# Context convolution mixing layer followed by a routed top-4 expert feed-forward

A Trainium2 kernel in raw Bass, and a series of changes to it. Each change is traced through the code, then its result is given.

The kernel convolves pairwise products of the context with Toeplitz matrices on the tensor engine, contracts the result with the queries, adds it to x, normalises, and runs a shared expert and sixteen routed experts over two groups of four batches. Each engine has its own instruction stream, and counting semaphores order the streams. For group 0 the work goes in four blocks: `first_block` sums terms and takes statistics on the vector engine, `h_block` transposes normalised rows into `acc[k % 2]`, `h_hi_block` copies them into `hhi` on the scalar engine, and `h_lo_block` writes the remainder into `hlo` and increments `s_hl`. The tensor engine forms router logits and expert products from the `hhi` and `hlo` parts. `sum_logits`, `scores` and `combine` turn the logits into expert weights, and the expert loops follow for each group.

## The inputs

The reference program's inputs, by name, type and shape:

~~~text
x: float32 [8, 128, 256]
ctx_2048: float32 [8, 128, 256]
L0_xattn_ssm_kernel: float32 [16, 256]
L0_xattn_D: float32 [16]
L0_ffn_router_w: float32 [16, 256]
L0_ffn_router_bias: float32 [16]
L0_ffn_expert_gate_w: float32 [16, 128, 256]
L0_ffn_expert_up_w: float32 [16, 128, 256]
L0_ffn_expert_down_w: float32 [16, 256, 128]
L0_ffn_shared_gate_w: float32 [128, 256]
L0_ffn_shared_up_w: float32 [128, 256]
L0_ffn_shared_down_w: float32 [256, 128]
~~~

## The kernel

This version passes the check below. Parts that the changes do not touch are left out, as marked.

~~~python
from contextlib import ExitStack
import concourse.bass as bass
from concourse import mybir
from concourse.alu_op_type import AluOpType as ALU
F32 = mybir.dt.float32
F32R = mybir.dt.float32r
ACT = mybir.ActivationFunctionType
AX_X = mybir.AxisListType.X
P = 128
B = 8
L = 256
CH = L // P
HEADS = 16
HD = 8
PAIRS = HD * (HD + 1) // 2
E = 16
TOPK = 4
F = 128
WE = 6 * P
GU = 4 * P
GROUPS = [4, 4]
NG = len(GROUPS)
NBM = max(GROUPS)
B0 = [sum(GROUPS[:g]) for g in range(NG)]
STEPS = E + 1
HB = 4
BLOCKS = HEADS // HB
POOL_TERMS = 3
WARM_UP = 37
KVJ = 2
KV0 = 4
BC = HB * HD
ROWS = (STEPS - 2) // 3
LOOP_E = 3
AFTER = 2 + LOOP_E * BLOCKS
RING = 3
NTM = NBM * P
TOKEN_HALVES = (slice(0, NTM // 2), slice(NTM // 2, NTM))
R_LAST = (NG * STEPS - 1) % RING
EPS = 1e-5
SENT = -3.0e38
TAKEN = -1.0e38
SCW = E + TOPK
PAIR_AT = [sum(HD - e for e in range(d)) for d in range(HD)]
def build(nc, kpad, dskip, d_rows, ctx_t, x_nat, x_t, w_all, router_t, bias_rows, out_t):
    with ExitStack() as ctx:
        def sb(name, shape, dt=F32):
            return ctx.enter_context(nc.sbuf_tensor(name, shape, dt))
        def sem(name):
            return ctx.enter_context(nc.semaphore(name))
# ... lines 51 to 57 left out
        W = NBM * CH * PAIRS
        ZW = NBM * CH * BC
        kv = sb("kv", [P, 2, HB, W])
        Y = sb("Y", [P, 2, HB, W])
        Z = sb("Z", [P, 2, HD, ZW])
# ... lines 63 to 100 left out
        acc = [ctx.enter_context(nc.psum_tensor(f"acc{c}", [P, 512], F32)) for c in range(CH)]
        G = ctx.enter_context(nc.psum_tensor("G", [P, 512], F32))
        U = ctx.enter_context(nc.psum_tensor("U", [P, 512], F32))
        CB = ctx.enter_context(nc.psum_tensor("CB", [P, 512], F32))
        C = [ctx.enter_context(nc.psum_tensor(f"C{i}", [P, 512], F32)) for i in range(3)]
        cw_dram = nc.dram_tensor("combine_rows", (NG, E, NTM), F32, kind="Internal")
        toep_dram = nc.dram_tensor("toep_rows", (HEADS, P + L), F32, kind="Internal")
# ... lines 108 to 184 left out
        def gsl(g):
            return slice(B0[g] * CH, (B0[g] + GROUPS[g]) * CH)
        def lncols(i):
            return (4 * i, NBM) if i < 2 else (6 + i, 1) if i < 6 else (12, NBM)
        def wcols(s, first, n):
            return wraw[:, bass.ds(s * WE + first, n)]
        def toeplitz_rows(rows, h0, h1):
            return bass.AP(rows.tensor, rows.offset + h0 * (P + L) + 1, [[1, P], [P + L, h1 - h0], [1, L]])
        toep_h = toep[:, :].rearrange("p (h l) -> p h l", h=HEADS)
        d_diag = Z[:, 1, 0:2, :].rearrange("p e (h n) -> p (e h) n", n=P)
        def conv_bank(h):
            return (C[0], C[1], C[2], CB)[h]
        def routed_bank(g):
            return G if g else C[1]
        def routed_up_bank(g):
            return U if g else C[0]
        def idle_bank(h):
            return (CB, U)[h % 2]
        def xn_bank(k):
            return (G, U, C[1], C[2])[k]
        def x1_row(b):
            return C[b // 2][:, (b % 2) * L:(b % 2 + 1) * L]
        CW0 = 2 * E
        cw_rows = xnat[CW0:CW0 + E, B - 2:B, :].rearrange("p b l -> p (b l)")
        def cw_all(r):
            return xnat[:, 2 * r:2 * r + 2, :].rearrange("p b l -> p (b l)")
        x1_first = x1T[:, gsl(0), :].rearrange("p (k c) n -> p k c n", c=CH)
        def result_part(t, g, c):
            return t[:, gsl(g), :].rearrange("p (a c) n -> p c a n", c=CH)[:, c]
        def query_half(g, a):
            return qT[:, gsl(g), :].rearrange("p (a c) n -> p a (c n)", a=2)[:, a, :]
        TERMS = [(d, d, 0, d) for d in range(HD)] + [(d, HD - d, d, 0) for d in range(1, HD)]
        def terms(tt, g, k, buf, first, last):
            y = Y[:, buf].rearrange("p h (c n) -> p h c n", n=PAIRS)
            q = qT[:, gsl(g), bass.ds(k * BC, BC)].rearrange("p c (h i) -> p h c i", i=HD)
            z = Z[:, buf].rearrange("p e (c h j) -> p e h c j", h=HB, j=HD)
            for d, e, qi, zj in TERMS[first:last]:
                ins = tt(z[:, e, :, :, zj:zj + HD - d], y[:, :, :, PAIR_AT[d]:PAIR_AT[d] + HD - d],
                         q[:, :, :, qi:qi + HD - d], ALU.mult)
            return ins
        @block.sync
        def _(sp):
            sp.dma_start(xnat[:, 0:NBM, :], x_nat[0:NBM].rearrange("b p l -> p b l")).then_inc(s_x[0], 16)
            sp.dma_start(ctxT[:, gsl(0), :], ctx_t[:, gsl(0), :]).then_inc(s_ctx[0], 16)
            sp.dma_start(toep_h[:, 0:HB, :], toeplitz_rows(kpad, 0, HB)).then_inc(s_toep0, 16)
            sp.dma_start(xnat[:, NBM:B, :], x_nat[NBM:B].rearrange("b p l -> p b l")).then_inc(s_x[1], 16)
            sp.wait_ge(s_kd, 1)
            sp.dma_start(kdram, krow[:, :]).then_inc(s_kout, 16)
# ... lines 233 to 241 left out
            def combine_row(g, e, r):
                row = cw_dram.ap()[g, bass.ds(e, 1), :].to_broadcast([P, NTM])
                sp.dma_start(cw_all(r), row).then_inc(s_cw[r], 16)
# ... lines 245 to 267 left out
        def _(pool):
            tt = nc.gpsimd.tensor_tensor
            def rsqrt(i):
                pool.wait_ge(s_var, i + 1)
                c, n = lncols(i)
                tt(rstd[:, c:c + n], veps[:, c:c + n], mhalf[:, 0:n], ALU.pow).then_inc(s_rstd, 1)
            def kv_block(g, k, buf, first=0, last=HD):
                x = ctxT[:, gsl(g), bass.ds(k * BC, BC)].rearrange("p c (h i) -> p h c i", i=HD)
                dst = kv[:, buf, :, :].rearrange("p h (c n) -> p h c n", n=PAIRS)
                for d in range(first, last):
                    ins = tt(dst[:, :, :, PAIR_AT[d]:PAIR_AT[d] + HD - d], x[:, :, :, 0:HD - d],
                             x[:, :, :, d:HD], ALU.mult)
                if last == HD:
                    ins.then_inc(s_kv, 1)
            def pool_terms(k):
                pool.wait_ge(s_y, HB * (k + 1))
                if k >= 2:
                    pool.wait_ge(s_xsum, k - 1)
                terms(tt, 0, k, k % 2, HD, HD + POOL_TERMS).then_inc(s_pterms, 1)
            def add_half(k):
                pool.wait_ge(s_terms, k + 1)
                pool.wait_ge(s_pterms, k)
                z = Z[:, k % 2]
                tt(z[:, 0:2, :], z[:, 0:2, :], z[:, 4:6, :], ALU.add).then_inc(s_zp, 1)
            def gate_up_lo(n, r, s):
                pool.wait_ge(s_wgh, n + 1)
                tt(wlo[:, r, 0:GU], wcols(s, 0, GU), whi[:, r, 0:GU].bitcast(F32), ALU.subtract).then_inc(s_wgl, 1)
            def act_lo(g, n, r):
                pool.wait_ge(s_ah, n + 1)
                nt = GROUPS[g] * P
                tt(alo[:, r, 0:nt], av[:, r, 0:nt], ahi[:, r, 0:nt].bitcast(F32), ALU.subtract).then_inc(s_al, 1)
# ... lines 299 to 337 left out
            for g in range(NG):
# ... lines 339 to 342 left out
                def lo_parts(n, n_at, s):
                    gate_up_lo(n + 2, (n_at + 2) % RING, s + 2)
                    act_lo(g, n, n_at % RING)
                def turn(k, rest, first):
                    for j in range(LOOP_E):
                        n = n0 + 2 + j
                        lo_parts(k * LOOP_E + n, n, k * LOOP_E + (2 + j))
                        if rest and j == 0:
                            kv_block(g + 1, k + 1, 0, first=KVJ)
                        if first and j == 2:
                            pool.wait_ge(s_conv, k * HB + HB * (BLOCKS + 2))
                            kv_block(g + 1, k + 2, 0, last=KVJ)
# ... lines 355 to 358 left out
                with pool.Fori(0, BLOCKS - 2) as k:
                    turn(k, nxt, nxt)
                turn(BLOCKS - 2, nxt, False)
                turn(BLOCKS - 1, False, False)
                for s in range(AFTER, STEPS):
                    n = n0 + s
# ... lines 365 to 371 left out
        def _(act):
            def normalise(i, dst, src):
                act.wait_ge(s_nb, i + 1)
                c, n = lncols(i)
                for b in range(n):
                    ins = nc.scalar.activation(dst(b), src(b), ACT.Identity, bias=nbias[:, c + b:c + b + 1],
                                               scale=rstd[:, c + b:c + b + 1])
                ins.then_inc(s_norm, 1)
            def query_rows(g):
                act.wait_ge(s_x[g], 16)
                act.wait_ge(s_nb, g + 1)
                if g:
                    act.wait_ge(s_qtp, 2 * g)
                c, n = lncols(g)
                for b in range(n):
                    ins = nc.scalar.activation(hn[:, b, :], xnat[:, B0[g] + b, :], ACT.Identity,
                                               bias=nbias[:, c + b:c + b + 1], scale=rstd[:, c + b:c + b + 1])
                    if b % 2:
                        ins.then_inc(s_qn, 1)
            def queries(g):
                act.wait_ge(s_qtp, 2 * g + 1)
                ins = nc.scalar.copy(query_half(g, 0), acc[0][:, :])
                if g:
                    act.wait_ge(s_qtp, 2 * g + 2)
                    ins = nc.scalar.copy(query_half(g, 1), acc[1][:, :])
                ins.then_inc(s_q, 1)
            def evacuate(g, k, buf, bank, first=0, last=HB):
                for h in range(first, last):
                    act.wait_ge(s_conv, k * HB + (HB * BLOCKS * g + h + 1))
                    nc.scalar.copy(Y[:, buf, h, :], bank(h)[:, 0:W]).then_inc(s_y, 1)
            def squares(g, k, buf):
                x = ctxT[:, gsl(g), k * BC:(k + 1) * BC].rearrange("p c (h i) -> p h c i", i=HD)
                dst = kv[:, buf, :, :].rearrange("p h (c n) -> p h c n", n=PAIRS)
                nc.scalar.activation(dst[:, :, :, 0:HD], x, ACT.Square).then_inc(s_sq, 1)
            def gate_up_hi(r, s):
                nc.scalar.copy(whi[:, r, 0:GU], wcols(s, 0, GU)).then_inc(s_wgh, 1)
            def down_hi(r, s):
                nc.scalar.copy(whi[:, r, GU:WE], wcols(s, GU, WE - GU)).then_inc(s_wdh, 1)
            def silu(g, n, bank=G):
                act.wait_ge(s_g, n + 1)
                nt = GROUPS[g] * P
                nc.scalar.activation(sg[:, 0:nt], bank[:, 0:nt], ACT.Silu).then_inc(s_silu, 1)
            def act_hi(g, n, r):
                act.wait_ge(s_a, n + 1)
                nt = GROUPS[g] * P
                nc.scalar.copy(ahi[:, r, 0:nt], av[:, r, 0:nt]).then_inc(s_ah, 1)
            def x1_block(k):
                act.wait_ge(s_xsum, k + 1)
                nc.scalar.copy(x1_first[:, k], xn_bank(k)[:, L:2 * L].rearrange("p (c n) -> p c n", c=CH)).then_inc(s_x1f, 1)
            def norm_block(k):
                normalise(2 + k, lambda b: hn[:, 0, :], lambda b: xn_bank(k)[:, 0:L])
            def h_hi_block(k):
                act.wait_ge(s_htp, k + 1)
                nc.scalar.copy(hhi[:, 0, :, k * P:(k + 1) * P],
                               acc[k % 2][:, 0:L].rearrange("p (c n) -> p c n", c=CH)).then_inc(s_hh, 1)
            def scores(g):
                act.wait_ge(s_lsum, g + 1)
                nc.scalar.activation(score[:, :, :], logits[:, :, :], ACT.Sigmoid).then_inc(s_sc, 1)
            def combine_in_place(g):
                act.wait_ge(s_ctp, g + 1)
                if g:
                    act.wait_ge(s_cst, 16 * g)
                nc.scalar.copy(cw_rows, C[2][CW0:CW0 + E, :]).then_inc(s_cwt, 1)
                nc.scalar.copy(combT[:, :], C[2][:, :]).then_inc(s_comb, 1)
            act.dma_start(dcol[:, :], d_rows).then_inc(s_dcol, 16)
            act.dma_start(krow[:, :], kpad).then_inc(s_k, 16)
            act.dma_start(drow[:, :], dskip).then_inc(s_k, 16)
            act.dma_start(rraw[:, :], router_t).then_inc(s_router, 16)
            act.dma_start(bias[:, :], bias_rows).then_inc(s_bias, 16)
            act.wait_ge(s_const, 1)
            nc.scalar.copy(act_scratch[:, :], mhalf[:, :])
            act.wait_ge(s_ctx[0], 16)
            squares(0, 0, 0)
            squares(0, 1, 1)
            query_rows(0)
            act.wait_ge(s_router, 16)
            nc.scalar.copy(router_w[:, :, 0:E], rraw[:, :].rearrange("p (c e) -> p c e", c=CH)).then_inc(s_rhi, 1)
            queries(0)
            evacuate(0, 0, 0, conv_bank)
# ... lines 451 to 485 left out
            for g in range(NG):
# ... lines 487 to 513 left out
                with act.Fori(0, BLOCKS - 1) as k:
                    turn(k, nxt)
                turn(BLOCKS - 1, False)
                for s in range(AFTER, STEPS):
                    n = n0 + s
# ... lines 519 to 527 left out
                    if nxt and s == 15:
                        act.wait_ge(s_htp, BLOCKS + 1)
                        nc.scalar.copy(hhi[:, 1, 0, :], C[2][:, :]).then_inc(s_hh, 1)
                        nc.scalar.copy(hhi[:, 1, 1, :], C[0][:, :]).then_inc(s_hh, 1)
                if nxt:
                    scores(g + 1)
            for i, t in enumerate(TOKEN_HALVES):
                act.wait_ge(s_a_last, i + 1)
                nc.scalar.copy(ahi[:, R_LAST, t], av[:, R_LAST, t]).then_inc(s_ah_last, 1)
        @block.vector
        def _(dve):
            tt = nc.vector.tensor_tensor
            chain = [0]
            def link(ins):
                chain[0] += 1
                ins.then_inc(s_chain, 1)
                dve.wait_ge(s_chain, chain[0])
            def statistics(i, rows):
                c, n = lncols(i)
                for b in range(n):
                    ins = nc.vector.bn_stats(stats[:, b, :], rows(b))
                link(ins)
                for b in range(n):
                    ins = nc.vector.bn_aggr(mv[:, c + b, :], stats[:, b, :])
                link(ins)
                nc.vector.tensor_scalar(veps[:, c:c + n], mv[:, c:c + n, 1], EPS, None,
                                        ALU.add).then_inc(s_var, 1)
            def did(ins):
                chain[0] += 1
                ins.then_inc(s_chain, 1)
                return chain[0]
            def norm_bias(i):
                dve.wait_ge(s_rstd, i + 1)
                c, n = lncols(i)
                nc.vector.scalar_tensor_tensor(out=nbias[:, c:c + n], in0=mv[:, c:c + n, 0], scalar=-1.0,
                                               in1=rstd[:, c:c + n], op0=ALU.mult, op1=ALU.mult).then_inc(s_nb, 1)
            def add_to_x(g, k, buf):
                z = Z[:, buf, 0, :].rearrange("p (b c n) -> p b c n", c=CH, n=BC)
                if g == 0:
                    x = x1_first[:, k].rearrange("p c (b n) -> p c b n", n=BC)
                    z = z.rearrange("p b c n -> p c b n")
                else:
                    x = x1T[:, gsl(g), bass.ds(k * BC, BC)].rearrange("p (b c) n -> p b c n", c=CH)
                tt(x, x, z, ALU.add).then_inc(s_x1, 1)
            def first_terms(k):
                dve.wait_ge(s_y, HB * (k + 1))
                if k >= 2:
                    dve.wait_ge(s_xsum, k - 1)
                if k == 0:
                    ins = terms(tt, 0, k, k % 2, 0, len(TERMS))
                else:
                    terms(tt, 0, k, k % 2, 0, HD)
                    ins = terms(tt, 0, k, k % 2, HD + POOL_TERMS, len(TERMS))
                ins.then_inc(s_terms, 1)
            def first_block(k):
                z = Z[:, k % 2]
                c, _ = lncols(2 + k - 1)
                if k < BLOCKS:
                    first_terms(k)
                if k >= 1:
                    dve.wait_ge(s_xn, k)
                    seen = did(nc.vector.bn_stats(stats[:, 0, :], xn_bank(k - 1)[:, 0:L]))
                if k >= 2:
                    h_lo_block(k - 2)
                if k >= 1:
                    dve.wait_ge(s_chain, seen)
                    seen = did(nc.vector.bn_aggr(mv[:, c, :], stats[:, 0, :]))
                if k < BLOCKS:
                    dve.wait_ge(s_terms, k + 1)
                    if k == 0:
                        four = did(tt(z[:, 0:4, :], z[:, 0:4, :], z[:, 4:8, :], ALU.add))
                    else:
                        dve.wait_ge(s_pterms, k)
                        four = did(tt(z[:, 2:4, :], z[:, 2:4, :], z[:, 6:8, :], ALU.add))
                if k >= 1:
                    dve.wait_ge(s_chain, seen)
                    nc.vector.tensor_scalar(veps[:, c:c + 1], mv[:, c:c + 1, 1], EPS, None, ALU.add).then_inc(s_var, 1)
                if k < BLOCKS:
                    if k >= 1:
                        dve.wait_ge(s_zp, k)
                    dve.wait_ge(s_chain, four)
                    tt(z[:, 0:2, :], z[:, 0:2, :], z[:, 2:4, :], ALU.add).then_inc(s_two, 1)
                if k >= 1:
                    norm_bias(2 + k - 1)
                if k == BLOCKS - 1:
                    dve.wait_ge(s_two, BLOCKS)
                    link(tt(z[:, 0, :], z[:, 0, :], z[:, 1, :], ALU.add))
                    add_to_x(0, k, k % 2)
            def next_terms(g, k, first, last):
                return terms(tt, g, k, 0, first, last)
            def next_sums(g, k):
                z = Z[:, 0]
                for i, half in enumerate((4, 2, 1)):
                    if i == 0:
                        dve.wait_ge(s_terms, k + (BLOCKS * g + 1))
                    else:
                        dve.wait_ge(s_sum, 3 * k + (3 * BLOCKS * (g - 1) + i))
                    tt(z[:, 0:half, :], z[:, 0:half, :], z[:, half:2 * half, :], ALU.add).then_inc(s_sum, 1)
                dve.wait_ge(s_sum, 3 * k + (3 * BLOCKS * (g - 1) + 3))
                add_to_x(g, k, 0)
            def down_lo(n, r, s):
                dve.wait_ge(s_wdh, n + 1)
                tt(wlo[:, r, GU:WE], wcols(s, GU, WE - GU), whi[:, r, GU:WE].bitcast(F32),
                   ALU.subtract).then_inc(s_wdl, 1)
            def activations(g, n, r, at, uses=None, last=False, up_bank=U):
                nt = GROUPS[g] * P
                dve.wait_ge(s_silu, n + 1)
                gate = sg
                if at is not None:
                    if uses is None:
                        dve.wait_ge(s_spr, g + 1)
                        weights = CB[:, 0:nt]
                    else:
                        dve.wait_ge(s_cw[r], uses)
                        weights = cw_all(r)[:, 0:nt]
                    tt(tw[:, 0:nt], sg[:, 0:nt], weights, ALU.mult).then_inc(s_t, 1)
                    dve.wait_ge(s_t, at + 1)
                    gate = tw
                dve.wait_ge(s_u, n + 1)
                if last:
                    for t in TOKEN_HALVES:
                        tt(av[:, r, t], gate[:, t], up_bank[:, t], ALU.mult).then_inc(s_a_last, 1)
                else:
                    tt(av[:, r, 0:nt], gate[:, 0:nt], up_bank[:, 0:nt], ALU.mult).then_inc(s_a, 1)
            def loaded(g, s):
                return 16 * (ROWS * g + (s - 2) // RING + 1)
            def h_lo_block(k):
                dve.wait_ge(s_hh, k + 1)
                tt(hlo[:, 0, :, k * P:(k + 1) * P], acc[k % 2][:, 0:L].rearrange("p (c n) -> p c n", c=CH),
                   hhi[:, 0, :, k * P:(k + 1) * P].bitcast(F32), ALU.subtract).then_inc(s_hl, 1)
            def sum_logits(g, bank):
                dve.wait_ge(s_lg, g + 1)
                parts = bank[:, 0:NBM * 2 * E].rearrange("p (b i e) -> p b i e", i=2, e=E)
                link(nc.vector.tensor_copy(logits[:, :, :], parts[:, :, 0, :]))
                tt(logits[:, :, :], logits[:, :, :], parts[:, :, 1, :], ALU.add).then_inc(s_lsum, 1)
            def combine(g):
                n = GROUPS[g]
                dve.wait_ge(s_sc, g + 1)
                dve.wait_ge(s_cinit, 2)
                link(tt(choice[:, 0:n, 0:E], score[:, 0:n, :],
                        bias[:, :].unsqueeze(1).to_broadcast([P, n, E]), ALU.add))
                for b in range(n):
                    ins = nc.vector.max(top[:, b, :], choice[:, b, 0:E])
                link(ins)
                link(nc.vector.memset(top[:, 0:n, TOPK:8], SENT))
                for b in range(n):
                    ins = nc.vector.match_replace(out=left[:, b, :], in_to_replace=top[:, b, :],
                                                  in_values=choice[:, b, :], imm_value=TAKEN)
                link(ins)
                link(tt(chosen[:, 0:n, :], choice[:, 0:n, 0:E], left[:, 0:n, 0:E], ALU.not_equal))
                link(tt(wts[:, 0:n, :], score[:, 0:n, :], chosen[:, 0:n, :], ALU.mult))
                summed = did(nc.vector.tensor_reduce(tot[:, 0:n], wts[:, 0:n, :], AX_X, ALU.add))
                activations(g, g * STEPS, g * STEPS % RING, None)
                dve.wait_ge(s_chain, summed)
                link(nc.vector.tensor_scalar(tot[:, 0:n], tot[:, 0:n], 1e-20, None, ALU.add))
                link(nc.vector.reciprocal(tinv[:, 0:n], tot[:, 0:n]))
                whole = comb[:, 0:n, CW0:CW0 + E].bitcast(F32)
                link(tt(whole, wts[:, 0:n, :], tinv[:, 0:n].unsqueeze(2).to_broadcast([P, n, E]), ALU.mult))
                link(nc.vector.tensor_copy(comb[:, 0:n, 0:E], whole))
                tt(comb[:, 0:n, E:2 * E], whole, comb[:, 0:n, 0:E].bitcast(F32),
                   ALU.subtract).then_inc(s_cx, 1)
            def result(g):
                for c in range(CH):
                    dve.wait_ge(s_acc, CH * g + c + 1)
                    if g == 0:
                        x = x1_first[:, :, c, :]
                        y = acc[c][:, :].rearrange("p (k n) -> p k n", k=BLOCKS)
                    else:
                        x = x1T[:, gsl(g), :].rearrange("p (b c) n -> p c b n", c=CH)[:, c]
                        y = acc[c][:, :].rearrange("p (b n) -> p b n", n=P)
                    tt(x, y, x, ALU.add).then_inc(s_res, 1)
            nc.vector.memset(comb[:, :, :].bitcast(F32), 0.0).then_inc(s_cinit, 1)
            nc.vector.memset(choice[:, :, :], SENT).then_inc(s_cinit, 1)
            dve.wait_ge(s_x[0], 16)
            statistics(0, lambda b: xnat[:, b, :])
            dve.wait_ge(s_dcol, 16)
            dve.wait_ge(s_const, 1)
            tt(d_diag, flip[:, :].unsqueeze(1).to_broadcast([P, HB, P]),
               dcol[:, 0:HB].unsqueeze(2).to_broadcast([P, HB, P]), ALU.mult).then_inc(s_ddiag, 1)
            dve.wait_ge(s_ctx[0], 16)
            x = ctxT[:, gsl(0), 0:BC].rearrange("p c (h i) -> p h c i", i=HD)
            dst = kv[:, 0, :, :].rearrange("p h (c n) -> p h c n", n=PAIRS)
            for d in range(1, KV0):
                ins = tt(dst[:, :, :, PAIR_AT[d]:PAIR_AT[d] + HD - d], x[:, :, :, 0:HD - d], x[:, :, :, d:HD], ALU.mult)
                if d == 1:
                    dve.wait_ge(s_k, 32)
# ... lines 714 to 716 left out
            dve.wait_ge(s_toep0, 16)
            dve.wait_ge(s_ddiag, 1)
            tt(toep_h[:, 0:HB, 0:P], toep_h[:, 0:HB, 0:P], d_diag, ALU.add).then_inc(s_tdiag, 1)
            dve.wait_ge(s_x[1], 16)
            statistics(1, lambda b: xnat[:, NBM + b, :])
            dve.wait_ge(s_rhi, 1)
            tt(router_w[:, :, E:2 * E], rraw[:, :].rearrange("p (c e) -> p c e", c=CH),
               router_w[:, :, 0:E].bitcast(F32), ALU.subtract).then_inc(s_rlo, 1)
            dve.wait_ge(s_qtp, 2)
            nc.vector.tensor_copy(query_half(0, 1), acc[1][:, :]).then_inc(s_q1, 1)
            norm_bias(1)
            dve.wait_ge(s_q1, 1)
            dve.wait_ge(s_q, 1)
            dve.wait_ge(s_xT[0], 16)
            for k in range(BLOCKS + 1):
                first_block(k)
            dve.wait_ge(s_w[0], 16)
            down_lo(0, 0, 0)
            h_lo_block(BLOCKS - 1)
            dve.wait_ge(s_bias, 16)
            dve.wait_ge(s_const, 3)
            nc.vector.tensor_copy(sel[:, :], selcol[:, 0:1].to_broadcast([P, P])).then_inc(s_sel, 1)
            sum_logits(0, C[0])
            combine(0)
            for g in range(NG):
                n0 = g * STEPS
                nxt = g + 1 < NG
                down_lo(n0 + 1, (n0 + 1) % RING, 1)
                if g:
                    result(g - 1)
                if nxt:
                    dve.wait_ge(s_q, g + 2)
                    dve.wait_ge(s_xT[g + 1], 16)
                activations(g, n0 + 1, (n0 + 1) % RING, g * E, up_bank=routed_up_bank(g))
                down_lo(n0 + 2, (n0 + 2) % RING, 2)
                def turn(k):
                    for j in range(LOOP_E):
                        n = n0 + 2 + j
                        activations(g, k * LOOP_E + n, n % RING, k * LOOP_E + (g * E + 1 + j), k * 16 + loaded(g, 2 + j))
                        down_lo(k * LOOP_E + (n + 1), (n + 1) % RING, k * LOOP_E + (3 + j))
                        if nxt and j == 0:
                            dve.wait_ge(s_y, k * HB + (HB * BLOCKS * (g + 1) + HB))
                            dve.wait_ge(s_x1, k + 1)
                            next_terms(g + 1, k, 0, 7)
                        if nxt and j == 1:
                            next_terms(g + 1, k, 7, len(TERMS)).then_inc(s_terms, 1)
                            next_sums(g + 1, k)
                with dve.Fori(0, BLOCKS) as k:
                    turn(k)
                for s in range(AFTER, STEPS):
                    n = n0 + s
                    if nxt and s == 14:
                        dve.wait_ge(s_xn, BLOCKS + 1)
                        statistics(6, x1_row)
                    activations(g, n, n % RING, g * E + s - 1, loaded(g, s), not nxt and s == STEPS - 1)
                    if s + 1 < STEPS or nxt:
                        down_lo(n + 1, (n + 1) % RING, (s + 1) % STEPS)
                    if nxt and s == 14:
                        norm_bias(6)
                    if nxt and s == 15:
                        for c, src in enumerate((C[2], C[0])):
                            dve.wait_ge(s_hh, BLOCKS + c + 1)
                            ins = tt(hlo[:, 1, c, :], src[:, :], hhi[:, 1, c, :].bitcast(F32), ALU.subtract)
                        ins.then_inc(s_hl, 1)
                if nxt:
                    sum_logits(g + 1, C[1])
                    combine(g + 1)
            for i, t in enumerate(TOKEN_HALVES):
# ... lines 785 to 789 left out
        def _(pe):
            mm = nc.tensor.matmul
            def keep_busy(n, bank):
                for i in range(n):
                    nc.tensor.transpose(bank[:, 0:P], ident[:, :], ident[:, :])
            def queries(g, a):
                pe.wait_ge(s_qn, 2 * g + a + 1)
                if g:
                    pe.wait_ge((s_q, s_q1)[a], g)
                for b in (2 * a, 2 * a + 1):
                    for c in range(CH):
                        at = (b % 2) * L + c * P
                        ins = nc.tensor.transpose(acc[a][:, at:at + P], hn[:, b, c * P:(c + 1) * P], ident[:, :])
                ins.then_inc(s_qtp, 1)
            def convolve(g, h, buf, out, matrices):
                m = kv[:, buf, h, :].rearrange("p (b c n) -> p b c n", c=CH, n=PAIRS)
                y = out[:, 0:W].rearrange("p (b c n) -> p b c n", c=CH, n=PAIRS)
                near, far = matrices[:, 0:P], matrices[:, P:L]
                mm(y[:, :, 0, :], near, m[:, :, 0, :], start=True, stop=True)
                mm(y[:, :, 1, :], near, m[:, :, 1, :], start=True, stop=False)
                mm(y[:, :, 1, :], far, m[:, :, 0, :], start=False, stop=True).then_inc(s_conv, 1)
            def convolve_first(k, first=0, last=HB):
                pe.wait_ge(s_kv, k + 1)
                pe.wait_ge(s_sq, k + 1)
                for h in range(first, last):
                    if k:
                        pe.wait_ge(s_y, HB * (k - 1) + h + 1)
                    convolve(0, h, k % 2, conv_bank(h), toep_h[:, HB * k + h, :])
            def sum_block(k):
                pe.wait_ge(s_two, k + 1)
                if k == 0:
                    pe.wait_ge(s_xT[0], 16)
                out = xn_bank(k)[:, L:2 * L].rearrange("p (c b n) -> p c b n", c=CH, n=BC)
                z = [Z[:, k % 2, e, :].rearrange("p (b c n) -> p c b n", c=CH, n=BC) for e in range(2)]
                x = x1_first[:, k].rearrange("p c (b n) -> p c b n", n=BC)
                mm(out, ident[:, :], x, start=True, stop=False)
                mm(out, ident[:, :], z[0], start=False, stop=False)
                mm(out, ident[:, :], z[1], start=False, stop=True).then_inc(s_xsum, 1)
            def x1_rows_block(k):
                if k < BLOCKS - 1:
                    pe.wait_ge(s_x1f, k + 1)
                else:
                    pe.wait_ge(s_x1, 1)
                for c in range(CH):
                    ins = nc.tensor.transpose(xn_bank(k)[:, c * P:(c + 1) * P], x1_first[:, k, c, :], ident[:, :])
                ins.then_inc(s_xn, 1)
            def h_block(k):
                pe.wait_ge(s_norm, k + 1)
                if k == 0:
                    pe.wait_ge(s_q, NG)
                if k >= 2:
                    pe.wait_ge(s_hl, k - 1)
                for c in range(CH):
                    ins = nc.tensor.transpose(acc[k % 2][:, c * P:(c + 1) * P], hn[:, 0, c * P:(c + 1) * P],
                                              ident[:, :])
                ins.then_inc(s_htp, 1)
            def product3(out, whi_, wlo_, xhi, xlo, start, stop):
                mm(out, whi_, xhi, start=start, stop=False, skip_group_check=True)
                mm(out, whi_, xlo, start=False, stop=False, skip_group_check=True)
                return mm(out, wlo_, xhi, start=False, stop=stop, skip_group_check=True)
            def router(g, b, bank):
                at = b * 2 * E
                for c in range(CH):
                    h1, h2 = (t[:, g % 2, c, b * P:(b + 1) * P] for t in (hhi, hlo))
                    mm(bank[:, at:at + 2 * E], h1, router_w[:, c, :], start=(c == 0), stop=False,
                       skip_group_check=True)
                    ins = mm(bank[:, at:at + E], h2, router_w[:, c, 0:E], start=False, stop=(c == CH - 1),
                             skip_group_check=True)
                return ins
            def combine_turned(g):
                pe.wait_ge(s_cx, g + 1)
                for b in range(GROUPS[g]):
                    ins = nc.tensor.transpose(C[2][:, b * P:(b + 1) * P], comb[:, b, :].bitcast(F32), ident[:, :])
                ins.then_inc(s_ctp, 1)
            def spread(g):
                pe.wait_ge(s_comb, g + 1)
                pe.wait_ge(s_sel, 1)
                if g:
                    pe.wait_ge(s_t, (g - 1) * E + 1)
                mm(CB[:, 0:GROUPS[g] * P], sel[:, :], combT[:, 0:GROUPS[g] * P], start=True,
                   stop=True).then_inc(s_spr, 1)
            def hidden(g, r, half, out, t=slice(0, NTM)):
                for c in range(CH):
                    at = (2 * half + c) * P
                    ins = product3(out[:, t], whi[:, r, at:at + P], wlo[:, r, at:at + P],
                                   hhi[:, g % 2, c, t], hlo[:, g % 2, c, t], c == 0, c == CH - 1)
                return ins
            def gate(g, n, r, bank=G):
                pe.wait_ge(s_wgl, n + 1)
                hidden(g, r, 0, bank).then_inc(s_g, 1)
            def up(g, r, bank=U):
                hidden(g, r, 1, bank).then_inc(s_u, 1)
            def down(g, n, r, first=False, last=False, with_spread=False):
                nt = GROUPS[g] * P
                pe.wait_ge(s_ah, n + 1)
                pe.wait_ge(s_wdl, n + 1)
                chunk = [slice(GU + c * P, GU + (c + 1) * P) for c in range(CH)]
                for c in range(CH):
                    mm(acc[c][:, 0:nt], whi[:, r, chunk[c]], ahi[:, r, 0:nt], start=first, stop=False,
                       skip_group_check=True)
                    mm(acc[c][:, 0:nt], wlo[:, r, chunk[c]], ahi[:, r, 0:nt], start=False, stop=False,
                       skip_group_check=True)
                if with_spread:
                    spread(g)
                pe.wait_ge(s_al, n + 1)
                for c in range(CH):
                    ins = mm(acc[c][:, 0:nt], whi[:, r, chunk[c]], alo[:, r, 0:nt], start=False, stop=last,
                             skip_group_check=True)
                    if last:
                        ins.then_inc(s_acc, 1)
            def down_last():
                def part(c, w, x, t, stop=False):
                    return mm(acc[c][:, t], w[:, R_LAST, GU + c * P:GU + (c + 1) * P], x[:, R_LAST, t], start=False,
                              stop=stop, skip_group_check=True)
                pe.wait_ge(s_wdl, NG * STEPS)
# ... lines 905 to 914 left out
            pe.wait_ge(s_const, 3)
            keep_busy(WARM_UP, acc[1])
            queries(0, 0)
            pe.wait_ge(s_kv0, 1)
# ... lines 919 to 926 left out
            pe.wait_ge(s_toep, 16)
            convolve_first(2, 0, 2)
            sum_block(0)
            convolve_first(2, 2, 3)
            x1_rows_block(0)
            convolve_first(2, 3)
            convolve_first(3, 0, 2)
            sum_block(1)
            convolve_first(3, 2, 3)
            x1_rows_block(1)
            convolve_first(3, 3)
            h_block(0)
            pe.wait_ge(s_y, HB * BLOCKS)
            keep_busy(18, CB)
            sum_block(2)
            h_block(1)
            x1_rows_block(2)
            pe.wait_ge(s_rlo, 1)
            router(0, 0, C[0])
            pe.wait_ge(s_kv, BLOCKS + 1)
            pe.wait_ge(s_sq, BLOCKS + 1)
            pe.wait_ge(s_norm, 2)
            for h in range(HB):
                if h >= 2:
                    pe.wait_ge(s_y, HB * BLOCKS + h - 1)
                convolve(1, h, 0, idle_bank(h), toep_h[:, h, :])
            pe.wait_ge(s_hl, 2)
            router(0, 1, C[0])
            h_block(2)
            x1_rows_block(3)
            half_a, half_b = TOKEN_HALVES
            pe.wait_ge(s_wgl, 1)
            hidden(0, 0, 0, G, half_a)
            pe.wait_ge(s_y, HB * BLOCKS + HB)
            hidden(0, 0, 1, U, half_a)
            keep_busy(6, CB)
            h_block(3)
            pe.wait_ge(s_hl, 3)
            router(0, 2, C[0])
            keep_busy(3, CB)
            pe.wait_ge(s_hl, 4)
            router(0, 3, C[0]).then_inc(s_lg, 1)
            hidden(0, 0, 0, G, half_b).then_inc(s_g, 1)
            hidden(0, 0, 1, U, half_b).then_inc(s_u, 1)
            for g in range(NG):
                n0 = g * STEPS
                nxt = g + 1 < NG
                if g:
                    pe.wait_ge(s_silu, n0)
                    gate(g, n0, n0 % RING)
                    pe.wait_ge(s_a, n0)
                    up(g, n0 % RING)
                    down(g - 1, n0 - 1, (n0 - 1) % RING, last=True)
                if g:
                    pe.wait_ge(s_silu, n0 + 1)
                gate(g, n0 + 1, (n0 + 1) % RING, routed_bank(g))
                if g:
                    combine_turned(g)
                    pe.wait_ge(s_a, n0 + 1)
                else:
                    pe.wait_ge(s_sc, 1)
                up(g, (n0 + 1) % RING, routed_up_bank(g))
                if g == 0:
# ... lines 990 to 1008 left out
                with pe.Fori(0, BLOCKS - 1) as k:
                    turn(k, nxt)
                turn(BLOCKS - 1, False)
                for s in range(AFTER, STEPS):
                    n = n0 + s
                    pe.wait_ge(s_silu, n)
                    gate(g, n, n % RING)
                    if nxt and s == 14:
                        pe.wait_ge(s_x1, 1 + BLOCKS)
                        for b in range(NBM):
                            for c in range(CH):
                                ins = nc.tensor.transpose(x1_row(b)[:, c * P:(c + 1) * P],
# ... lines 1021 to 1025 left out
                    if nxt and s == 15:
                        pe.wait_ge(s_norm, BLOCKS + 1)
                        for c, dst in enumerate((C[2], C[0])):
                            for b in range(NBM):
                                ins = nc.tensor.transpose(dst[:, b * P:(b + 1) * P], hn[:, b, c * P:(c + 1) * P],
                                                          ident[:, :])
                        ins.then_inc(s_htp, 1)
                if nxt:
                    pe.wait_ge(s_hl, BLOCKS + 1)
                    for b in range(NBM):
                        ins = router(g + 1, b, C[1])
                    ins.then_inc(s_lg, 1)
            down_last()
def kernel(x, ctx_2048, L0_xattn_ssm_kernel, L0_xattn_D, L0_ffn_router_w, L0_ffn_router_bias,
# ... lines 1040 to 1044 left out
    def positions_first(a):
        return np.ascontiguousarray(np.asarray(a).reshape(B, P, CH, P).transpose(3, 0, 2, 1).reshape(P, B * CH, P))
    def tokens_first(a):
        a = np.asarray(a)
        first = a[:NBM].reshape(NBM, BLOCKS, BC, CH, P).transpose(4, 1, 3, 0, 2).reshape(P, NBM * CH, P)
        second = a[NBM:].reshape(NBM, P, CH, P).transpose(3, 0, 2, 1).reshape(P, NBM * CH, P)
        return np.ascontiguousarray(np.concatenate([first, second], 1))
    def with_shared(shared, experts):
        return np.concatenate([np.asarray(shared)[None], np.asarray(experts)], 0)
    def in_first(w):
        return w.reshape(STEPS, F, CH, P).transpose(3, 0, 2, 1).reshape(P, STEPS, CH * F)
# ... lines 1056 to 1073 left out
    args = [nc.dram_tensor(name, a.shape, mybir.dt.from_np(a.dtype), kind="ExternalInput").ap()
            for name, a in arrays.items()]
    out = nc.dram_tensor("out_t", (P, B * CH, P), F32, kind="ExternalOutput").ap()
# ... lines 1077 to 1083 left out
~~~

## The check

Each version is built for the chip and then run in the instruction-level simulator with its race detector on. The run must end, and the outputs must be finite and agree with the reference within bounds. A version can fail by a data race (a PSUM bank conflict among them), a semaphore race, a deadlock, NaN or inf, wrong values, a read of memory that it has not written, or a refusal by the build. The simulator fills memory that was never written with NaN and refuses most reads of bytes that still belong to an earlier tile.

## Change 1, to the kernel above

~~~diff
--- before.py
+++ after.py
@@ -425,8 +425,13 @@
                 nc.scalar.copy(hhi[:, 0, :, k * P:(k + 1) * P],
                                acc[k % 2][:, 0:L].rearrange("p (c n) -> p c n", c=CH)).then_inc(s_hh, 1)
             def scores(g):
-                act.wait_ge(s_lsum, g + 1)
-                nc.scalar.activation(score[:, :, :], logits[:, :, :], ACT.Sigmoid).then_inc(s_sc, 1)
+                if g:
+                    act.wait_ge(s_lsum, g)
+                    src = logits[:, :, :]
+                else:
+                    act.wait_ge(s_lg, 1)
+                    src = C[0][:, 0:NBM * E].rearrange("p (b e) -> p b e", e=E)
+                nc.scalar.activation(score[:, :, :], src, ACT.Sigmoid).then_inc(s_sc, 1)
             def combine_in_place(g):
                 act.wait_ge(s_ctp, g + 1)
                 if g:
@@ -587,7 +592,7 @@
                 if k >= 1:
                     dve.wait_ge(s_xn, k)
                     seen = did(nc.vector.bn_stats(stats[:, 0, :], xn_bank(k - 1)[:, 0:L]))
-                if k >= 2:
+                if 2 <= k < BLOCKS:
                     h_lo_block(k - 2)
                 if k >= 1:
                     dve.wait_ge(s_chain, seen)
@@ -607,6 +612,8 @@
                         dve.wait_ge(s_zp, k)
                     dve.wait_ge(s_chain, four)
                     tt(z[:, 0:2, :], z[:, 0:2, :], z[:, 2:4, :], ALU.add).then_inc(s_two, 1)
+                if k == BLOCKS:
+                    h_lo_block(k - 2)
                 if k >= 1:
                     norm_bias(2 + k - 1)
                 if k == BLOCKS - 1:
@@ -732,11 +739,10 @@
                 first_block(k)
             dve.wait_ge(s_w[0], 16)
             down_lo(0, 0, 0)
-            h_lo_block(BLOCKS - 1)
             dve.wait_ge(s_bias, 16)
             dve.wait_ge(s_const, 3)
             nc.vector.tensor_copy(sel[:, :], selcol[:, 0:1].to_broadcast([P, P])).then_inc(s_sel, 1)
-            sum_logits(0, C[0])
+            h_lo_block(BLOCKS - 1)
             combine(0)
             for g in range(NG):
                 n0 = g * STEPS
@@ -847,6 +853,18 @@
                 mm(out, whi_, xhi, start=start, stop=False, skip_group_check=True)
                 mm(out, whi_, xlo, start=False, stop=False, skip_group_check=True)
                 return mm(out, wlo_, xhi, start=False, stop=stop, skip_group_check=True)
+            def router_first(b, lo_count=None):
+                out = C[0][:, b * E:(b + 1) * E]
+                for c in range(CH):
+                    h = hhi[:, 0, c, b * P:(b + 1) * P]
+                    mm(out, h, router_w[:, c, 0:E], start=(c == 0), stop=False)
+                    mm(out, h, router_w[:, c, E:2 * E], start=False, stop=False)
+                if lo_count is not None:
+                    pe.wait_ge(s_hl, lo_count)
+                for c in range(CH):
+                    ins = mm(out, hlo[:, 0, c, b * P:(b + 1) * P], router_w[:, c, 0:E], start=False,
+                             stop=(c == CH - 1))
+                return ins
             def router(g, b, bank):
                 at = b * 2 * E
                 for c in range(CH):
@@ -942,7 +960,7 @@
             h_block(1)
             x1_rows_block(2)
             pe.wait_ge(s_rlo, 1)
-            router(0, 0, C[0])
+            router_first(0)
             pe.wait_ge(s_kv, BLOCKS + 1)
             pe.wait_ge(s_sq, BLOCKS + 1)
             pe.wait_ge(s_norm, 2)
@@ -950,22 +968,22 @@
                 if h >= 2:
                     pe.wait_ge(s_y, HB * BLOCKS + h - 1)
                 convolve(1, h, 0, idle_bank(h), toep_h[:, h, :])
+            x1_rows_block(3)
+            h_block(2)
             pe.wait_ge(s_hl, 2)
-            router(0, 1, C[0])
-            h_block(2)
-            x1_rows_block(3)
+            router_first(1)
             half_a, half_b = TOKEN_HALVES
             pe.wait_ge(s_wgl, 1)
             hidden(0, 0, 0, G, half_a)
             pe.wait_ge(s_y, HB * BLOCKS + HB)
             hidden(0, 0, 1, U, half_a)
-            keep_busy(6, CB)
+            keep_busy(3, CB)
             h_block(3)
             pe.wait_ge(s_hl, 3)
-            router(0, 2, C[0])
+            router_first(2)
             keep_busy(3, CB)
-            pe.wait_ge(s_hl, 4)
-            router(0, 3, C[0]).then_inc(s_lg, 1)
+            pe.wait_ge(s_hh, BLOCKS)
+            router_first(3, BLOCKS).then_inc(s_lg, 1)
             hidden(0, 0, 0, G, half_b).then_inc(s_g, 1)
             hidden(0, 0, 1, U, half_b).then_inc(s_u, 1)
             for g in range(NG):
~~~

The change accumulates group 0's logits in C[0] through router_first, has scores(0) read them there in place of sum_logits(0, C[0]), and moves two h_lo_block calls and x1_rows_block(3). Two things are to be checked: whether block 0 of hlo is written before router_first(0) reads it, and whether s_lsum, compared with g in scores, still orders group 1's Sigmoid after its logits.

In `first_block(2)`, `h_lo_block(0)` is issued between `bn_stats` and `bn_aggr`. The third `s_two` increment follows in the same pass, behind `bn_aggr`, the `four` sum and its `s_chain` wait. The Trainium skill's page "PSUM — Partial Sum Buffer" gives the vector queue as a strict FIFO. `sum_block(2)` waits for `s_two` 3 and precedes `router_first(0)`, so block 0 of `hlo` is written, and block 0 of `hhi` too, since `h_lo_block(0)` waited for `s_hh` 1. Blocks 1, 2 and 3 bring `s_hl` to 2, 3 and 4, the counts waited for. `x1_rows_block(3)` needs `s_x1` from `first_block(3)`, whose latest tensor work is `x1_rows_block(2)` and `h_block(1)`, both earlier.

With `sum_logits(0, C[0])` gone, the first increment of `s_lsum` is `sum_logits(1, C[1])`, so a wait for 1 in `scores(1)` covers group 1. `scores(0)` waits for `s_lg` 1 and reads 64 columns, four blocks of 16. The first `up` into `C[0]` waits for `s_sc` 1.

Verdict: it passes the check.

Result: the version passed the check.

## Change 2, on top of change 1

~~~diff
--- before.py
+++ after.py
@@ -688,9 +688,10 @@
                 dve.wait_ge(s_chain, summed)
                 link(nc.vector.tensor_scalar(tot[:, 0:n], tot[:, 0:n], 1e-20, None, ALU.add))
                 link(nc.vector.reciprocal(tinv[:, 0:n], tot[:, 0:n]))
+                inverse = tinv[:, 0:n].unsqueeze(2).to_broadcast([P, n, E])
                 whole = comb[:, 0:n, CW0:CW0 + E].bitcast(F32)
-                link(tt(whole, wts[:, 0:n, :], tinv[:, 0:n].unsqueeze(2).to_broadcast([P, n, E]), ALU.mult))
-                link(nc.vector.tensor_copy(comb[:, 0:n, 0:E], whole))
+                tt(whole, wts[:, 0:n, :], inverse, ALU.mult)
+                link(tt(comb[:, 0:n, 0:E], wts[:, 0:n, :], inverse, ALU.mult))
                 tt(comb[:, 0:n, E:2 * E], whole, comb[:, 0:n, 0:E].bitcast(F32),
                    ALU.subtract).then_inc(s_cx, 1)
             def result(g):
~~~

The change computes comb[:, 0:n, 0:E] as a second product of wts and inverse instead of a copy of whole, and links only that second product. Two things are to be checked: whether whole is complete when the subtraction reads it, and whether the second product leaves in comb the same rounded value that the copy left.

The first `tt` writes `whole`, columns 32 to 47 of `comb`. The second `tt` writes columns 0 to 15 from `wts` and `inverse` and reads nothing of `whole`. `link` puts an `s_chain` increment on the second product and waits for it before the subtraction is issued. The Trainium skill's page "VectorE: DVE Perf Modes" says that a semaphore or one intervening operation removes a stale same-engine read. Here both stand between the write of `whole` and the subtraction, so `whole` is complete.

Both products have the same operands, and the vector engine computes in FP32, so both arrive at the same FP32 number. The copy read that number back from `whole` and stored it in the type of `comb`; the second product stores it in that type directly. The stored value is the same. The subtraction then reads the stored bits through `.bitcast(F32)`, so columns 16 to 31 hold the remainder of exactly that value.

Verdict: it passes the check.

Result: the version passed the check.

## Change 3, on top of change 2

~~~diff
--- before.py
+++ after.py
@@ -592,8 +592,6 @@
                 if k >= 1:
                     dve.wait_ge(s_xn, k)
                     seen = did(nc.vector.bn_stats(stats[:, 0, :], xn_bank(k - 1)[:, 0:L]))
-                if 2 <= k < BLOCKS:
-                    h_lo_block(k - 2)
                 if k >= 1:
                     dve.wait_ge(s_chain, seen)
                     seen = did(nc.vector.bn_aggr(mv[:, c, :], stats[:, 0, :]))
@@ -616,10 +614,13 @@
                     h_lo_block(k - 2)
                 if k >= 1:
                     norm_bias(2 + k - 1)
+                if 2 <= k < BLOCKS - 1:
+                    h_lo_block(k - 2)
                 if k == BLOCKS - 1:
                     dve.wait_ge(s_two, BLOCKS)
                     link(tt(z[:, 0, :], z[:, 0, :], z[:, 1, :], ALU.add))
                     add_to_x(0, k, k % 2)
+                    h_lo_block(k - 2)
             def next_terms(g, k, first, last):
                 return terms(tt, g, k, 0, first, last)
             def next_sums(g, k):
@@ -961,7 +962,7 @@
             h_block(1)
             x1_rows_block(2)
             pe.wait_ge(s_rlo, 1)
-            router_first(0)
+            router_first(0, 1)
             pe.wait_ge(s_kv, BLOCKS + 1)
             pe.wait_ge(s_sq, BLOCKS + 1)
             pe.wait_ge(s_norm, 2)
~~~

The change moves h_lo_block(0) after norm_bias and h_lo_block(1) after add_to_x in first_block, and calls router_first(0, 1), which waits on s_hl before its hlo products. Two things are to be checked: whether block 0 of hhi is written before the first products of router_first(0, 1) read it, and whether every s_hl wait can be met without a cycle between the engines.

`h_hi_block(0)` writes block 0 of `hhi` on the scalar engine. In the version it starts from, `norm_bias(3)` stands behind `h_lo_block(0)`, which waits for `s_hh` 1, and `norm_block(1)` waits for `s_nb` 4 from `norm_bias(3)`. The scalar queue gets through there only with `h_hi_block(0)` ahead of `norm_block(1)`, and no scalar line changes. The Trainium skill's page "TensorE: Matmul & The Clock Gate" calls that queue strict FIFO. `h_block(1)` waits for `s_norm` 2 from `norm_block(1)`, so block 0 of `hhi` is written before `router_first(0, 1)`.

`h_lo_block(0)` needs `x1_rows_block(1)` and `h_block(0)`, both ahead of the wait for `s_hl` 1. `h_lo_block(1)` needs `x1_rows_block(2)` and `h_block(1)`, ahead of the wait for 2. `h_lo_block(2)` needs `x1_rows_block(3)` and `h_block(2)`, also ahead of that wait, and `norm_bias(5)` behind it releases `h_block(3)`. `h_lo_block(3)` needs `h_block(3)`, ahead of the waits for 3 and 4. Four increments meet these counts without a circle.

Verdict: it passes the check.

Result: the version passed the check.

## Change 4, on top of change 2

~~~diff
--- before.py
+++ after.py
@@ -592,7 +592,7 @@
                 if k >= 1:
                     dve.wait_ge(s_xn, k)
                     seen = did(nc.vector.bn_stats(stats[:, 0, :], xn_bank(k - 1)[:, 0:L]))
-                if 2 <= k < BLOCKS:
+                if k >= 2:
                     h_lo_block(k - 2)
                 if k >= 1:
                     dve.wait_ge(s_chain, seen)
@@ -616,10 +616,13 @@
                     h_lo_block(k - 2)
                 if k >= 1:
                     norm_bias(2 + k - 1)
+                if 2 <= k < BLOCKS - 1:
+                    h_lo_block(k - 2)
                 if k == BLOCKS - 1:
                     dve.wait_ge(s_two, BLOCKS)
                     link(tt(z[:, 0, :], z[:, 0, :], z[:, 1, :], ALU.add))
                     add_to_x(0, k, k % 2)
+                    h_lo_block(k - 2)
             def next_terms(g, k, first, last):
                 return terms(tt, g, k, 0, first, last)
             def next_sums(g, k):
@@ -961,7 +964,7 @@
             h_block(1)
             x1_rows_block(2)
             pe.wait_ge(s_rlo, 1)
-            router_first(0)
+            router_first(0, 1)
             pe.wait_ge(s_kv, BLOCKS + 1)
             pe.wait_ge(s_sq, BLOCKS + 1)
             pe.wait_ge(s_norm, 2)
~~~

The change widens the first h_lo_block guard in first_block to k >= 2, adds h_lo_block(k - 2) calls after norm_bias and add_to_x, and calls router_first(0, 1). Two things are to be checked: whether each s_hl threshold on the tensor engine stands for the hlo block read after it, and whether no hlo block is written while router_first or hidden reads it.

In `first_block(2)` the call under `if k >= 2:` writes block 0 for `s_hl` 1, and the call behind `norm_bias(3)` writes block 0 again for 2. `first_block(3)` writes block 1 for 3 and 4, `first_block(4)` writes block 2 for 5 and 6, and block 3 gives 7. The tensor engine waits for 1, 2, 3 and 4. The 1 covers only the first write of block 0, and the 4 in `router_first(3, BLOCKS)` is the second write of block 1.

The tensor engine reaches `router_first(0, 1)` through `s_two` 3, issued before `norm_bias(3)`, and `s_norm` 2, which needs `s_nb` 4 from `norm_bias(3)`. The second write of block 0 is the next vector instruction after that. The `s_hl` wait in `router_first(0, 1)` is met by the first write, so the `hlo` products and the rewrite of block 0 are unordered: a data race.

The rewrite stores the same bytes, so a read on either side of it would get the same values. The unordered read of block 3 lies further down the tensor queue and is met later.

Verdict: it fails with a data race.

Result: the version failed with a data race.

~~~text
RaceCondition: Single-core race (core 0)
READ(hlo) without proper synchronization with prior op WRITE(hlo) which is DVE instruction #85, but this READ is only synchronized with DVE instructions through #84.
Prior Instruction I-1079 : DVE TensorTensor wait:S[h_hi]>=1 out=[dt.float32r@hlo_set:[[2048, 128], [512, 2], [1, 128]]] in=[dt.float32@acc0_set:[[512, 128], [1, 256]], dt.float32@hhi_set:[[2048, 128], [512, 2], [1, 128]]] op=AluOpType.subtract  update:S[h_lo]++1
Current Instruction I-1740 :  PE Matmult wait:S[h_lo]>=1 out=[dt.float32@C0_set:[[512, 128], [1, 16]]] in=[dt.float32r@router_w_set:[[64, 128], [1, 16]], dt.float32r@hlo_set:[[2048, 128], [1, 128]]] start_tensor_calc=False stop_tensor_calc=False tile_size=(128, 128) tile_position=(0, 0) 
~~~

## Change 5, on top of change 2

~~~diff
--- before.py
+++ after.py
@@ -612,8 +612,6 @@
                         dve.wait_ge(s_zp, k)
                     dve.wait_ge(s_chain, four)
                     tt(z[:, 0:2, :], z[:, 0:2, :], z[:, 2:4, :], ALU.add).then_inc(s_two, 1)
-                if k == BLOCKS:
-                    h_lo_block(k - 2)
                 if k >= 1:
                     norm_bias(2 + k - 1)
                 if k == BLOCKS - 1:
~~~

The change removes the h_lo_block(k - 2) call that first_block makes at k == BLOCKS, leaving its guard of 2 <= k < BLOCKS as it is. Two things are to be checked: whether block 2 of hlo is written before router_first(2) reads it, and whether s_hl reaches the count that router_first(3, BLOCKS) waits for.

`first_block` now calls `h_lo_block(k - 2)` only under `if 2 <= k < BLOCKS:`, at k = 2 and 3, for blocks 0 and 1. That brings `s_hl` to 2. After `down_lo(0, 0, 0)` and the copy into `sel`, `h_lo_block(BLOCKS - 1)` writes block 3 and brings `s_hl` to 3. It waits for `s_hh` 4, which follows `h_block(3)`. `h_block(3)` waits for `s_hl` 2 and stands ahead of the tensor engine's wait for 3, so that wait is met by the write of block 3. `router_first(2)` then reads `hlo[:, 0, c, 2 * P:3 * P]`, columns 256 to 383, which the calls for blocks 0, 1 and 3 do not touch. It reads bytes that were never written.

`router_first(3, BLOCKS)` waits for 4, and `s_hl` stands at 3. The next increment, under `if nxt and s == 15:`, is behind `combine(0)`, which waits for `s_sc` from `scores(0)` and so for `s_lg` from `router_first(3, BLOCKS)`. That circle stands behind `router_first(2)` on the tensor queue, so the unwritten read is met first.

Verdict: it reads memory that it has not written, or goes out of bounds.

Result: the version read memory that it had not written, or went out of bounds.

~~~text
RuntimeError: Attempt to read data for sbuf tensor hlo (id: 22) accessed memory that's uninitialized
~~~
